# A change to a kernel

A Trainium2 kernel in Tile. Each change is traced through the code before it is run; then its result is given, and at the end why.

## The kernel

This version passes the check below.

~~~python
import math
from contextlib import ExitStack
import concourse.bass as bass
import concourse.tile as tile
from concourse import mybir
from concourse.bass import ts
from concourse.masks import make_identity
from concourse._compat import with_exitstack
F32 = mybir.dt.float32
U32 = mybir.dt.uint32
U8 = mybir.dt.uint8
AF = mybir.ActivationFunctionType
ALU = mybir.AluOpType
AX = mybir.AxisListType
P = 128
EPS = 1e-5
NEG = 1e30
SCALING = 2.0
@with_exitstack
def kernel_body(
    ctx: ExitStack,
    tc: tile.TileContext,
    x: bass.AP,
    mem: bass.AP,
    mask: bass.AP,
    w_t: bass.AP,
    ar_t: bass.AP,
    lb: bass.AP,
    out: bass.AP,
):
    nc = tc.nc
    B, S, D = x.shape
    M = mem.shape[1]
    O = w_t.shape[1]
    ER = lb.shape[0]
    E = ar_t.shape[1] - ER
    R = ER // E
    KD = D // P
    HB = 512
    NH = O // HB
    NT = B * S // P
    TPB = S // P
    QD = D // 4
    NB = 32
    xf = x.rearrange("b s d -> (b s) d")
    of = out.rearrange("b s d -> (b s) d")
    memf = mem.rearrange("b m d -> (b m) d")
    NP = NT // 2
    PPB = TPB // 2
    KH = KD // 2
    ON_PE = 2
    const = ctx.enter_context(tc.tile_pool(name="const", bufs=1))
    xpool = ctx.enter_context(tc.tile_pool(name="xpool", bufs=5))
    spool = ctx.enter_context(tc.tile_pool(name="spool", bufs=4))
    wide = ctx.enter_context(tc.tile_pool(name="wide", bufs=2))
    sums = ctx.enter_context(tc.tile_pool(name="sums", bufs=1))
    memp = ctx.enter_context(tc.tile_pool(name="memp", bufs=2))
    small = ctx.enter_context(tc.tile_pool(name="small", bufs=3))
    dram = ctx.enter_context(tc.tile_pool(name="dram", bufs=3, space=bass.MemoryType.DRAM))
    ps_at = ctx.enter_context(tc.tile_pool(name="ps_at", bufs=1, space=bass.MemoryType.PSUM))
    ps_rt = ctx.enter_context(tc.tile_pool(name="ps_rt", bufs=1, space=bass.MemoryType.PSUM))
    ps_ro = ctx.enter_context(tc.tile_pool(name="ps_ro", bufs=1, space=bass.MemoryType.PSUM))
    ps_po = ctx.enter_context(tc.tile_pool(name="ps_po", bufs=3, space=bass.MemoryType.PSUM))
    ps_ch = ctx.enter_context(tc.tile_pool(name="ps_ch", bufs=1, space=bass.MemoryType.PSUM))
    def load_blocked(dst, rows):
        v = rows.rearrange("(t i) d -> i t d", i=NB)
        for q in range(4):
            nc.sync.dma_start(
                out=dst[q * NB : (q + 1) * NB], in_=v[:, :, q * QD : (q + 1) * QD]
            )
    def transpose_blocked(dst, src):
        nc.vector.transpose(
            dst.rearrange("p k (t i) -> p t k i", i=NB),
            src.rearrange("p t (k i) -> p t k i", i=NB),
        )
    xts, xss = {}, {}
    def load_x(u: int):
        rows = xf[2 * u * P : (2 * u + 2) * P, :]
        xss[u] = []
        for r in range(2 if u >= ON_PE else 0):
            xs = spool.tile([P, 4, QD], F32, tag="xs", name=f"xs_{u}_{r}")
            load_blocked(xs, rows[r * P : (r + 1) * P, :])
            xss[u].append(xs)
        xt = xpool.tile([P, 2, D], F32, tag="xt", name=f"xt_{u}")
        v = rows.rearrange("(j p) d -> p j d", p=P)
        if u:
            nc.sync.dma_start(out=xt, in_=v)
        else:
            for r in range(2):
                nc.sync.dma_start(out=xt[:, r, :], in_=v[:, r, :])
        xts[u] = xt
    mems = {}
    def load_mem(b: int):
        m = memp.tile([2 * M, D], F32, tag="mem", name=f"mem_{b}")
        for h in range(2):
            nc.sync.dma_start(out=m[h * M : (h + 1) * M, :], in_=mem[b])
        mems[b] = m
    mask_u8 = const.tile([P, B * M], U8, name="mask_u8")
    nc.sync.dma_start(
        out=mask_u8, in_=mask.rearrange("b m -> (b m)").partition_broadcast(P)
    )
    load_mem(0)
    load_x(0)
    art_sb = const.tile([P, KD, ER + E], F32, name="art_sb")
    art_v = ar_t.rearrange("(q k i) c -> q i k c", q=4, i=NB)
    wt_v = w_t.rearrange("(q k i) o -> q i k o", q=4, i=NB)
    load_x(1)
    for q in range(4):
        nc.sync.dma_start(out=art_sb[q * NB : (q + 1) * NB, :, :], in_=art_v[q])
    blk = {}
    lb_sb = const.tile([ER, O], F32, name="lb_sb")
    for kh, oh in ((0, 0), (1, 0), (0, 1), (1, 1)):
        w = const.tile([P, KH, HB], F32, name=f"w{kh + 1}{oh + 1}")
        for q in range(4):
            nc.sync.dma_start(
                out=w[q * NB : (q + 1) * NB, :, :],
                in_=wt_v[q][:, kh * KH : (kh + 1) * KH, ts(oh, HB)],
            )
        blk[kh + 1, oh + 1] = w
        if (kh, oh) == (1, 0):
            nc.sync.dma_start(out=lb_sb, in_=lb)
    ident = const.tile([P, P], F32, name="ident")
    make_identity(nc, ident)
    eps_sb = const.tile([P, 2], F32, name="eps_sb")
    nc.gpsimd.memset(eps_sb[:, 0:1], EPS)
    nc.gpsimd.memset(eps_sb[:, 1:2], EPS * D)
    iota_e = const.tile([P, 2, E], F32, name="iota_e")
    for e in range(E):
        nc.gpsimd.memset(iota_e[:, :, e : e + 1], float(e))
    bias = const.tile([P, B, M], F32, name="bias")
    nc.vector.tensor_copy(bias.rearrange("p b m -> p (b m)"), mask_u8)
    valid = const.tile([P, B], F32, name="valid")
    nc.vector.tensor_reduce(valid, bias, AX.X, ALU.max)
    nc.vector.tensor_scalar(bias, bias, NEG, -NEG, ALU.mult, ALU.add)
    nc.vector.tensor_scalar(lb_sb, lb_sb, SCALING, None, ALU.mult)
    def row_stats(mv, src, name: str, parts: int = P):
        st = small.tile([P, D // HB, 6], F32, tag="st", name=f"st_{name}", bufs=4)
        for c in range(D // HB):
            nc.vector.bn_stats(st[:parts, c, :], src[:, ts(c, HB)])
        nc.vector.bn_aggr(mv, st[:parts])
    def layernorm_stats(u: int, name: str, by: float):
        mv = small.tile([P, 2, 2], F32, tag="mv_" + name, name=f"mv_{name}{u}")
        for r in range(2):
            row_stats(mv[:, r, :], xts[u][:, r, :], f"{name}{u}_{r}")
        std = small.tile([P, 2, 1], F32, tag="std_" + name, name=f"std_{name}{u}")
        e = eps_sb[:, 0:1] if by == 1 else eps_sb[:, 1:2]
        nc.scalar.activation(std, mv[:, :, 1:2], AF.Sqrt, bias=e, scale=float(by))
        rstd = small.tile([P, 2, 1], F32, tag="rstd_" + name, name=f"rstd_{name}{u}")
        nc.vector.reciprocal(rstd, std)
        return mv, rstd
    mem_ts = {}
    def transpose_pe(dst, src, name: str):
        for c in range(KD // 4):
            tr = ps_po.tile([P, 4, P], F32, tag="po", name=f"tr_{name}_{c}")
            for i in range(4):
                nc.tensor.transpose(tr[:, i, :], src[:, ts(4 * c + i, P)], ident)
            nc.scalar.copy(dst[:, 4 * c : 4 * c + 4, :], tr)
    def blocked(src):
        return src.rearrange("p (q k i) -> p k q i", q=4, i=NB)
    def prepare_mem(b: int):
        m = mems[b]
        mv = small.tile([P, 2], F32, tag="mv_mem", name=f"mv_mem_{b}")
        row_stats(mv[:M], m[:M], f"mem_{b}", M)
        for chunks in (True, False) if b == 0 else (True,):
            mc = wide.tile([P, D], F32, tag="xT", name=f"memc_{b}_{chunks}")
            nc.vector.tensor_scalar(
                mc[:M].rearrange("p (k q i) -> p k q i", q=4, i=NB) if chunks else mc[:M],
                blocked(m[:M]) if chunks else m[:M],
                mv[:M, 0:1],
                None,
                ALU.subtract,
            )
            mt = memp.tile([P, KD, M], F32, tag="memT", name=f"memT_{b}_{chunks}")
            tr = ps_at.tile([P, KD, M], F32, tag="at", name=f"trm_{b}_{chunks}")
            for k in range(KD):
                nc.tensor.transpose(tr[:, k, :], mc[:M, ts(k, P)], ident[:M, :M])
            nc.scalar.copy(mt, tr)
            mem_ts[b, chunks] = mt
        nc.gpsimd.tensor_scalar(m, m, valid[:, b : b + 1], None, ALU.mult)
    x_ts, scs, sts, ps, pts, mvs, hds, hss = {}, {}, {}, {}, {}, {}, {}, {}
    def att_turn(u: int):
        x_ts[u] = []
        for r in range(2):
            t = wide.tile([P, KD, P], F32, tag="xT", name=f"xT_{u}_{r}")
            if u < ON_PE:
                transpose_pe(t, xts[u][:, r, :], f"x{u}_{r}")
            else:
                transpose_blocked(t, xss[u][r])
            x_ts[u].append(t)
        sts[u] = layernorm_stats(u, "att", D)[1]
    def att_scores(u: int):
        mt = mem_ts[u // PPB, u >= ON_PE]
        sct = ps_at.tile([2 * M, P], F32, tag="at", name=f"sct_{u}")
        for k in range(KD):
            for r in range(2):
                nc.tensor.matmul(
                    sct[r * M : (r + 1) * M, :],
                    mt[:, k, :],
                    x_ts[u][r][:, k, :],
                    start=(k == 0),
                    stop=(k == KD - 1),
                )
        scs[u] = small.tile([2 * M, P], F32, tag="tp", name=f"scts_{u}")
        nc.scalar.copy(scs[u], sct)
    def att_softmax(u: int):
        b, rstd = u // PPB, sts.pop(u)
        sc = ps_at.tile([P, 2, M], F32, tag="at", name=f"sc_{u}")
        nc.tensor.transpose(sc.rearrange("p j m -> p (j m)"), scs.pop(u), ident)
        s = small.tile([P, 2, M], F32, tag="s", name=f"s_{u}")
        for r in range(2):
            nc.vector.scalar_tensor_tensor(
                s[:, r, :], sc[:, r, :], rstd[:, r, :], bias[:, b, :], ALU.mult, ALU.add
            )
        mx = small.tile([P, 2], F32, tag="mx", name=f"mx_{u}")
        nc.vector.tensor_reduce(mx, s, AX.X, ALU.max, negate=True)
        den = small.tile([P, 2], F32, tag="den", name=f"den_{u}")
        for r in range(2):
            nc.scalar.activation(
                s[:, r, :], s[:, r, :], AF.Exp, bias=mx[:, r : r + 1],
                accum_out=den[:, r : r + 1],
            )
        rden = small.tile([P, 2], F32, tag="rden", name=f"rden_{u}")
        nc.vector.reciprocal(rden, den)
        nc.vector.tensor_tensor(s, s, rden.unsqueeze(2).to_broadcast([P, 2, M]), ALU.mult)
        ps[u] = s
    def att_turn_p(u: int):
        ptp = ps_at.tile([2 * M, P], F32, tag="at", name=f"ptp_{u}")
        nc.tensor.transpose(ptp, ps.pop(u).rearrange("p j m -> p (j m)"), ident)
        pts[u] = small.tile([2 * M, P], F32, tag="tp", name=f"pt_{u}")
        nc.scalar.copy(pts[u], ptp)
    def att_readout(u: int, c: int):
        m = mems[u // PPB]
        ro = ps_ro.tile([P, 2, HB], F32, tag="ro", name=f"ro_{u}_{c}")
        for r in range(2):
            rows = slice(r * M, (r + 1) * M)
            nc.tensor.matmul(
                ro[:, r, :], pts[u][rows, :], m[rows, ts(c, HB)], start=True, stop=True
            )
        xc = xts[u][:, :, ts(c, HB)]
        nc.vector.tensor_tensor(xc, ro, xc, ALU.add)
    def att_norm(u: int):
        xt = xts[u]
        mv, rstd = layernorm_stats(u, "ffn", 1)
        hss[u] = []
        if u >= ON_PE:
            hds[u] = dram.tile([2 * P, D], F32, tag="hd", name=f"hd_{u}")
        for r in range(2):
            h = wide.tile([P, D], F32, tag="h", name=f"h_{u}_{r}")
            nc.vector.tensor_scalar(
                h.rearrange("p (k q i) -> p k q i", q=4, i=NB) if u < ON_PE else h,
                blocked(xt[:, r, :]) if u < ON_PE else xt[:, r, :],
                mv[:, r, 0:1],
                rstd[:, r, :],
                ALU.subtract,
                ALU.mult,
            )
            if u < ON_PE:
                hss[u].append(h)
            else:
                nc.sync.dma_start(out=hds[u][r * P : (r + 1) * P, :], in_=h)
    hts, axls, wes, axwts, sms = {}, {}, {}, {}, {}
    def rt_load(u: int):
        for r in range(2 if u >= ON_PE else 0):
            hsw = wide.tile([P, D], F32, tag="hs", name=f"hs_{u}_{r}")
            hs = hsw.rearrange("p (t c) -> p t c", t=4)
            load_blocked(hs, hds[u][r * P : (r + 1) * P, :])
            hss[u].append(hs)
    def rt_turn(u: int):
        hts[u] = []
        for r in range(2):
            h_t = wide.tile([P, KD, P], F32, tag="hT", name=f"hT_{u}_{r}", bufs=6)
            if u < ON_PE:
                transpose_pe(h_t, hss[u][r], f"h{u}_{r}")
            else:
                transpose_blocked(h_t, hss[u][r])
            hts[u].append(h_t)
    def rt_low_rank(u: int):
        axls[u] = small.tile([P, 2, ER + E], F32, tag="axl", name=f"axl_{u}")
        pa = ps_rt.tile([P, 2, ER + E], F32, tag="rt", name=f"pa_{u}")
        for r in range(2):
            for k in range(KD):
                nc.tensor.matmul(
                    pa[:, r, :], hts[u][r][:, k, :], art_sb[:, k, :],
                    start=(k == 0), stop=(k == KD - 1),
                )
        nc.scalar.copy(axls[u], pa)
    def rt_top(u: int):
        axl = axls[u]
        top = small.tile([P, 2, 8], F32, tag="top", name=f"top_{u}")
        idx = small.tile([P, 2, 8], U32, tag="idx", name=f"idx_{u}")
        for r in range(2):
            lg = axl[:, r, ER : ER + E]
            nc.vector.max(top[:, r, :], lg)
            nc.vector.max_index(idx[:, r, :], top[:, r, :], lg)
        idf = small.tile([P, 2, 2], F32, tag="idf", name=f"idf_{u}")
        nc.vector.tensor_copy(idf, idx[:, :, 0:2])
        dl = small.tile([P, 2, 1], F32, tag="dl", name=f"dl_{u}")
        nc.vector.tensor_tensor(dl, top[:, :, 1:2], top[:, :, 0:1], ALU.subtract)
        e2 = small.tile([P, 2, 1], F32, tag="e2", name=f"e2_{u}")
        nc.scalar.activation(e2, dl, AF.Exp)
        w1 = small.tile([P, 2, 1], F32, tag="w1", name=f"w1_{u}")
        nc.vector.tensor_scalar(w1, e2, 1.0, None, ALU.add)
        nc.vector.reciprocal(w1, w1)
        w2 = small.tile([P, 2, 1], F32, tag="w2", name=f"w2_{u}")
        nc.vector.tensor_tensor(w2, w1, e2, ALU.mult)
        we = small.tile([P, 2, E], F32, tag="we", name=f"we_{u}")
        we2 = small.tile([P, 2, E], F32, tag="we2", name=f"we2_{u}")
        for t, i, w in ((we, 0, w1), (we2, 1, w2)):
            nc.vector.tensor_tensor(
                t, iota_e, idf[:, :, i : i + 1].to_broadcast([P, 2, E]), ALU.is_equal
            )
            nc.vector.tensor_tensor(t, t, w.to_broadcast([P, 2, E]), ALU.mult)
        nc.vector.tensor_tensor(we, we, we2, ALU.add)
        for r in range(2):
            ax_e = axl[:, r, :ER].rearrange("p (e r) -> p e r", r=R)
            nc.vector.tensor_tensor(
                ax_e, ax_e, we[:, r, :].unsqueeze(2).to_broadcast([P, E, R]), ALU.mult
            )
    def rt_turn_low_rank(u: int):
        axl = axls.pop(u)
        trw = ps_rt.tile([ER, 2, P], F32, tag="rt", name=f"trw_{u}")
        for r in range(2):
            nc.tensor.transpose(trw[:, r, :], axl[:, r, :ER], ident)
        axwts[u] = small.tile([ER, 2, P], F32, tag="axwt", name=f"axwt_{u}")
        nc.scalar.copy(axwts[u], trw)
    def rt_sums(u: int):
        a11, a12 = hts[u][0][:, :KH, :], hts[u][0][:, KH:, :]
        a21, a22 = hts[u][1][:, :KH, :], hts[u][1][:, KH:, :]
        s1, s2, s3, s4 = [
            sums.tile([P, KH, P], F32, tag=f"s{i}", name=f"s{i}_{u}") for i in range(1, 5)
        ]
        for o, x1, x2, op in (
            (s1, a21, a22, ALU.add),
            (s2, s1, a11, ALU.subtract),
            (s3, a11, a21, ALU.subtract),
            (s4, a12, s2, ALU.subtract),
        ):
            nc.vector.tensor_tensor(o, x1, x2, op)
        sms[u] = s1, s2, s3, s4
    def stage(u: int):
        xt, axwt = xts[u], axwts.pop(u)
        top_t, bot_t = hts.pop(u)
        a11, a12, a22 = top_t[:, :KH, :], top_t[:, KH:, :], bot_t[:, KH:, :]
        s1, s2, s3, s4 = sms.pop(u)
        rows = of[2 * u * P : (2 * u + 2) * P, :]
        rt, at = u + 1 < NP, u + 2 < NP
        def block(bank, a, w, start: bool):
            for k in range(KH):
                nc.tensor.matmul(
                    bank, a[:, k, :], w[:, k, :], start=(start and k == 0),
                    stop=(k == KH - 1), skip_group_check=True,
                )
        def lora(bank, r: int, c: int):
            nc.tensor.matmul(
                bank, axwt[:, r, :], lb_sb[:, ts(c, HB)], start=False, stop=True,
                skip_group_check=True,
            )
        def add(bank, r: int, c: int):
            xc = xt[:, r, ts(c, HB)]
            nc.vector.tensor_tensor(xc, bank, xc, ALU.add)
        def bank_of(i: int):
            return ps_po.tile([P, HB], F32, tag="po", name=f"po_{u}_{i}")
        if rt:
            rt_load(u + 1)
        if u + 3 < NP:
            load_x(u + 3)
            b = (u + 3) // PPB
            if b not in mems:
                load_mem(b)
        if at:
            att_scores(u + 2)
        chain = ps_ch.tile([P, HB], F32, tag="ch", name=f"ch_{u}")
        block(chain, a11, w11, True)
        add(chain, 0, 0)
        if at:
            att_softmax(u + 2)
        if rt:
            rt_turn(u + 1)
        b2 = bank_of(2)
        block(b2, a12, w21, True)
        lora(b2, 0, 0)
        add(b2, 0, 0)
        block(chain, s2, t2, False)
        add(chain, 0, 1)
        if at:
            att_turn_p(u + 2)
        b5 = bank_of(5)
        block(b5, s1, t1, True)
        add(b5, 1, 1)
        if at:
            att_readout(u + 2, 0)
        if rt:
            rt_low_rank(u + 1)
        block(chain, s3, t3, False)
        add(chain, 1, 0)
        if at:
            att_readout(u + 2, 1)
        if rt:
            rt_top(u + 1)
        block(b5, s4, w22, False)
        lora(b5, 0, 1)
        add(b5, 0, 1)
        nc.sync.dma_start(out=rows[:P, :], in_=xt[:, 0, :])
        lora(chain, 1, 1)
        add(chain, 1, 1)
        if at:
            att_norm(u + 2)
        if rt:
            rt_turn_low_rank(u + 1)
            rt_sums(u + 1)
        b4 = bank_of(4)
        block(b4, a22, t4, True)
        lora(b4, 1, 0)
        add(b4, 1, 0)
        nc.sync.dma_start(out=rows[P:, :], in_=xt[:, 1, :])
        if u + 3 < NP:
            b = (u + 3) // PPB
            if (b, True) not in mem_ts:
                prepare_mem(b)
            att_turn(u + 3)
    def attention(u: int):
        att_scores(u)
        att_softmax(u)
        att_turn_p(u)
        for c in range(D // HB):
            att_readout(u, c)
        att_norm(u)
    prepare_mem(0)
    att_turn(0)
    attention(0)
    rt_turn(0)
    rt_low_rank(0)
    rt_top(0)
    rt_turn_low_rank(0)
    rt_sums(0)
    w11, w21, w22, w12 = blk[1, 1], blk[2, 1], blk[2, 2], blk[1, 2]
    t2, t3, t4 = [const.tile([P, KH, HB], F32, name=f"t{i}") for i in (2, 3, 4)]
    t1 = w12
    for o, x1, x2, op in (
        (t3, w22, w12, ALU.subtract),
        (t2, t3, w11, ALU.add),
        (t1, w12, w11, ALU.subtract),
        (t4, w21, t2, ALU.subtract),
    ):
        for k in range(KH):
            nc.vector.tensor_tensor(o[:, k, :], x1[:, k, :], x2[:, k, :], op)
    att_turn(1)
    attention(1)
    load_x(2)
    att_turn(2)
    for u in range(NP):
        stage(u)
_OUT_SHAPE = (8, 1024, 1024)
def kernel(**inputs):
    import numpy as _np
    import concourse.bacc as _bacc
    import concourse.tile as _tile
    from concourse import mybir as _mybir
    from concourse.bass_utils import run_bass_kernel_spmd as _run
    lora_a = _np.asarray(inputs["L0_ffn_lora_A"])
    lora_b = _np.asarray(inputs["L0_ffn_lora_B"])
    n_e, n_r, d_in = lora_a.shape
    router = _np.asarray(inputs["L0_ffn_router_w"])
    laid_out = {
        "x": _np.asarray(inputs["x"]),
        "ctx": _np.asarray(inputs["ctx_2048"]),
        "mask": _np.asarray(inputs["mask_BxS2_bk0"]),
        "w_t": _np.asarray(inputs["L0_ffn_weight"]).T,
        "ar_t": _np.concatenate([lora_a.reshape(n_e * n_r, d_in), router], axis=0).T,
        "lb": lora_b.transpose(0, 2, 1).reshape(n_e * n_r, lora_b.shape[1]),
    }
    nc = _bacc.Bacc("TRN2", target_bir_lowering=False, num_devices=1)
    arrays, args = {}, []
    for name, a in laid_out.items():
        a = _np.ascontiguousarray(a)
        arrays[f"in_{name}_dram"] = a
        args.append(
            nc.dram_tensor(
                f"in_{name}_dram", a.shape, _mybir.dt.from_np(a.dtype), kind="ExternalInput"
            ).ap()
        )
    args.append(
        nc.dram_tensor("out_0_dram", _OUT_SHAPE, _mybir.dt.float32, kind="ExternalOutput").ap()
    )
    with _tile.TileContext(nc) as tc:
        kernel_body(tc, *args)
    r = _run(nc, [arrays], core_ids=[0])
    return r.results[0]["out_0_dram"]
~~~

## The check

Each version is built for the chip and then run in the instruction-level simulator with its race detector on. The run must end, and the outputs must be finite and agree with the reference within bounds. A version can fail by a data race, a semaphore race, a deadlock, NaN or inf, wrong values, a read of memory that it has not written, or a refusal by the build. The simulator fills memory that was never written with NaN and refuses most reads of bytes that still belong to an earlier tile. Tile gives a tile its slot at its first write; tiles of one tag take their slots in the order in which the code first writes them, while other ready work may be reordered; a deadlock over slots is found when the kernel is built.

## Change 1, to the kernel above

~~~diff
--- before.py
+++ after.py
@@ -48,7 +48,7 @@
     NP = NT // 2
     PPB = TPB // 2
     KH = KD // 2
-    ON_PE = 2
+    ON_PE = 1
     const = ctx.enter_context(tc.tile_pool(name="const", bufs=1))
     xpool = ctx.enter_context(tc.tile_pool(name="xpool", bufs=5))
     spool = ctx.enter_context(tc.tile_pool(name="spool", bufs=4))
@@ -58,9 +58,8 @@
     small = ctx.enter_context(tc.tile_pool(name="small", bufs=3))
     dram = ctx.enter_context(tc.tile_pool(name="dram", bufs=3, space=bass.MemoryType.DRAM))
     ps_at = ctx.enter_context(tc.tile_pool(name="ps_at", bufs=1, space=bass.MemoryType.PSUM))
-    ps_rt = ctx.enter_context(tc.tile_pool(name="ps_rt", bufs=1, space=bass.MemoryType.PSUM))
     ps_ro = ctx.enter_context(tc.tile_pool(name="ps_ro", bufs=1, space=bass.MemoryType.PSUM))
-    ps_po = ctx.enter_context(tc.tile_pool(name="ps_po", bufs=3, space=bass.MemoryType.PSUM))
+    ps_po = ctx.enter_context(tc.tile_pool(name="ps_po", bufs=2, space=bass.MemoryType.PSUM))
     ps_ch = ctx.enter_context(tc.tile_pool(name="ps_ch", bufs=1, space=bass.MemoryType.PSUM))
     def load_blocked(dst, rows):
         v = rows.rearrange("(t i) d -> i t d", i=NB)
@@ -90,26 +89,16 @@
                 nc.sync.dma_start(out=xt[:, r, :], in_=v[:, r, :])
         xts[u] = xt
     mems = {}
-    def load_mem(b: int):
-        m = memp.tile([2 * M, D], F32, tag="mem", name=f"mem_{b}")
-        for h in range(2):
-            nc.sync.dma_start(out=m[h * M : (h + 1) * M, :], in_=mem[b])
-        mems[b] = m
-    mask_u8 = const.tile([P, B * M], U8, name="mask_u8")
-    nc.sync.dma_start(
-        out=mask_u8, in_=mask.rearrange("b m -> (b m)").partition_broadcast(P)
-    )
-    load_mem(0)
-    load_x(0)
+    def load_mem(b: int, halves=(0, 1)):
+        if b not in mems:
+            mems[b] = memp.tile([2 * M, D], F32, tag="mem", name=f"mem_{b}")
+        for h in halves:
+            nc.sync.dma_start(out=mems[b][h * M : (h + 1) * M, :], in_=mem[b])
     art_sb = const.tile([P, KD, ER + E], F32, name="art_sb")
     art_v = ar_t.rearrange("(q k i) c -> q i k c", q=4, i=NB)
     wt_v = w_t.rearrange("(q k i) o -> q i k o", q=4, i=NB)
-    load_x(1)
-    for q in range(4):
-        nc.sync.dma_start(out=art_sb[q * NB : (q + 1) * NB, :, :], in_=art_v[q])
     blk = {}
-    lb_sb = const.tile([ER, O], F32, name="lb_sb")
-    for kh, oh in ((0, 0), (1, 0), (0, 1), (1, 1)):
+    def load_w(kh: int, oh: int):
         w = const.tile([P, KH, HB], F32, name=f"w{kh + 1}{oh + 1}")
         for q in range(4):
             nc.sync.dma_start(
@@ -117,8 +106,22 @@
                 in_=wt_v[q][:, kh * KH : (kh + 1) * KH, ts(oh, HB)],
             )
         blk[kh + 1, oh + 1] = w
-        if (kh, oh) == (1, 0):
-            nc.sync.dma_start(out=lb_sb, in_=lb)
+    load_x(0)
+    load_mem(0, (0,))
+    mask_u8 = const.tile([P, B * M], U8, name="mask_u8")
+    nc.sync.dma_start(
+        out=mask_u8, in_=mask.rearrange("b m -> (b m)").partition_broadcast(P)
+    )
+    load_mem(0, (1,))
+    for q in range(4):
+        nc.sync.dma_start(out=art_sb[q * NB : (q + 1) * NB, :, :], in_=art_v[q])
+    load_w(0, 0)
+    load_x(1)
+    load_w(1, 0)
+    load_w(0, 1)
+    load_w(1, 1)
+    lb_sb = const.tile([ER, O], F32, name="lb_sb")
+    nc.sync.dma_start(out=lb_sb, in_=lb)
     ident = const.tile([P, P], F32, name="ident")
     make_identity(nc, ident)
     eps_sb = const.tile([P, 2], F32, name="eps_sb")
@@ -157,26 +160,43 @@
             nc.scalar.copy(dst[:, 4 * c : 4 * c + 4, :], tr)
     def blocked(src):
         return src.rearrange("p (q k i) -> p k q i", q=4, i=NB)
-    def prepare_mem(b: int):
+    mcs = {}
+    def centre_mem(b: int, chunks: bool):
         m = mems[b]
-        mv = small.tile([P, 2], F32, tag="mv_mem", name=f"mv_mem_{b}")
-        row_stats(mv[:M], m[:M], f"mem_{b}", M)
-        for chunks in (True, False) if b == 0 else (True,):
-            mc = wide.tile([P, D], F32, tag="xT", name=f"memc_{b}_{chunks}")
-            nc.vector.tensor_scalar(
-                mc[:M].rearrange("p (k q i) -> p k q i", q=4, i=NB) if chunks else mc[:M],
-                blocked(m[:M]) if chunks else m[:M],
-                mv[:M, 0:1],
-                None,
-                ALU.subtract,
-            )
-            mt = memp.tile([P, KD, M], F32, tag="memT", name=f"memT_{b}_{chunks}")
-            tr = ps_at.tile([P, KD, M], F32, tag="at", name=f"trm_{b}_{chunks}")
-            for k in range(KD):
-                nc.tensor.transpose(tr[:, k, :], mc[:M, ts(k, P)], ident[:M, :M])
-            nc.scalar.copy(mt, tr)
-            mem_ts[b, chunks] = mt
-        nc.gpsimd.tensor_scalar(m, m, valid[:, b : b + 1], None, ALU.mult)
+        if (b, "mv") not in mcs:
+            mv = small.tile([P, 2], F32, tag="mv_mem", name=f"mv_mem_{b}")
+            row_stats(mv[:M], m[:M], f"mem_{b}", M)
+            mcs[b, "mv"] = mv
+        mc = wide.tile([P, D], F32, tag="xT", name=f"memc_{b}_{chunks}")
+        nc.vector.tensor_scalar(
+            mc[:M].rearrange("p (k q i) -> p k q i", q=4, i=NB) if chunks else mc[:M],
+            blocked(m[:M]) if chunks else m[:M],
+            mcs[b, "mv"][:M, 0:1],
+            None,
+            ALU.subtract,
+        )
+        return mc
+    def void_mem(b: int):
+        nc.scalar.activation(mems[b], mems[b], AF.Identity, scale=valid[:, b : b + 1])
+    def turn_mem_pe(b: int, chunks: bool):
+        mc = centre_mem(b, chunks)
+        mt = memp.tile([P, KD, M], F32, tag="memT", name=f"memT_{b}_{chunks}")
+        tr = ps_at.tile([P, KD, M], F32, tag="at", name=f"trm_{b}_{chunks}")
+        for k in range(KD):
+            nc.tensor.transpose(tr[:, k, :], mc[:M, ts(k, P)], ident[:M, :M])
+        nc.scalar.copy(mt, tr)
+        mem_ts[b, chunks] = mt
+    def send_mem(b: int):
+        mc = centre_mem(b, False)
+        mcs[b] = dram.tile([M, D], F32, tag="md", name=f"md_{b}", bufs=2)
+        nc.sync.dma_start(out=mcs[b], in_=mc[:M])
+        void_mem(b)
+    def turn_mem(b: int):
+        ms = memp.tile([P, M // NB, QD], F32, tag="ms", name=f"ms_{b}", bufs=1)
+        load_blocked(ms, mcs[b])
+        mt = memp.tile([P, KD, M], F32, tag="memT", name=f"memT_{b}_True")
+        transpose_blocked(mt, ms)
+        mem_ts[b, True] = mt
     x_ts, scs, sts, ps, pts, mvs, hds, hss = {}, {}, {}, {}, {}, {}, {}, {}
     def att_turn(u: int):
         x_ts[u] = []
@@ -228,16 +248,18 @@
         nc.tensor.transpose(ptp, ps.pop(u).rearrange("p j m -> p (j m)"), ident)
         pts[u] = small.tile([2 * M, P], F32, tag="tp", name=f"pt_{u}")
         nc.scalar.copy(pts[u], ptp)
-    def att_readout(u: int, c: int):
+    def att_readout(u: int):
         m = mems[u // PPB]
-        ro = ps_ro.tile([P, 2, HB], F32, tag="ro", name=f"ro_{u}_{c}")
-        for r in range(2):
-            rows = slice(r * M, (r + 1) * M)
-            nc.tensor.matmul(
-                ro[:, r, :], pts[u][rows, :], m[rows, ts(c, HB)], start=True, stop=True
-            )
-        xc = xts[u][:, :, ts(c, HB)]
-        nc.vector.tensor_tensor(xc, ro, xc, ALU.add)
+        ro = ps_ro.tile([P, NH, 2, HB], F32, tag="ro", name=f"ro_{u}")
+        for c in range(NH):
+            for r in range(2):
+                rows = slice(r * M, (r + 1) * M)
+                nc.tensor.matmul(
+                    ro[:, c, r, :], pts[u][rows, :], m[rows, ts(c, HB)], start=True, stop=True
+                )
+        for c in range(NH):
+            xc = xts[u][:, :, ts(c, HB)]
+            nc.vector.tensor_tensor(xc, ro[:, c], xc, ALU.add)
     def att_norm(u: int):
         xt = xts[u]
         mv, rstd = layernorm_stats(u, "ffn", 1)
@@ -276,7 +298,7 @@
             hts[u].append(h_t)
     def rt_low_rank(u: int):
         axls[u] = small.tile([P, 2, ER + E], F32, tag="axl", name=f"axl_{u}")
-        pa = ps_rt.tile([P, 2, ER + E], F32, tag="rt", name=f"pa_{u}")
+        pa = ps_at.tile([P, 2, ER + E], F32, tag="at", name=f"pa_{u}")
         for r in range(2):
             for k in range(KD):
                 nc.tensor.matmul(
@@ -318,7 +340,7 @@
             )
     def rt_turn_low_rank(u: int):
         axl = axls.pop(u)
-        trw = ps_rt.tile([ER, 2, P], F32, tag="rt", name=f"trw_{u}")
+        trw = ps_at.tile([ER, 2, P], F32, tag="at", name=f"trw_{u}")
         for r in range(2):
             nc.tensor.transpose(trw[:, r, :], axl[:, r, :ER], ident)
         axwts[u] = small.tile([ER, 2, P], F32, tag="axwt", name=f"axwt_{u}")
@@ -364,9 +386,8 @@
             rt_load(u + 1)
         if u + 3 < NP:
             load_x(u + 3)
-            b = (u + 3) // PPB
-            if b not in mems:
-                load_mem(b)
+        if (u + 4) % PPB == 0 and u + 4 < NP:
+            load_mem((u + 4) // PPB)
         if at:
             att_scores(u + 2)
         chain = ps_ch.tile([P, HB], F32, tag="ch", name=f"ch_{u}")
@@ -388,13 +409,15 @@
         block(b5, s1, t1, True)
         add(b5, 1, 1)
         if at:
-            att_readout(u + 2, 0)
+            att_readout(u + 2)
         if rt:
             rt_low_rank(u + 1)
         block(chain, s3, t3, False)
         add(chain, 1, 0)
-        if at:
-            att_readout(u + 2, 1)
+        if (u + 4) % PPB == 0 and u + 4 < NP:
+            send_mem((u + 4) // PPB)
+        if (u + 3) % PPB == 0 and u + 3 < NP:
+            turn_mem((u + 3) // PPB)
         if rt:
             rt_top(u + 1)
         block(b5, s4, w22, False)
@@ -403,6 +426,8 @@
         nc.sync.dma_start(out=rows[:P, :], in_=xt[:, 0, :])
         lora(chain, 1, 1)
         add(chain, 1, 1)
+        if u == NP - 1:
+            nc.sync.dma_start(out=rows[P:, HB:], in_=xt[:, 1, HB:])
         if at:
             att_norm(u + 2)
         if rt:
@@ -412,27 +437,29 @@
         block(b4, a22, t4, True)
         lora(b4, 1, 0)
         add(b4, 1, 0)
-        nc.sync.dma_start(out=rows[P:, :], in_=xt[:, 1, :])
+        nc.sync.dma_start(
+            out=rows[P:, :HB] if u == NP - 1 else rows[P:, :],
+            in_=xt[:, 1, :HB] if u == NP - 1 else xt[:, 1, :],
+        )
         if u + 3 < NP:
-            b = (u + 3) // PPB
-            if (b, True) not in mem_ts:
-                prepare_mem(b)
             att_turn(u + 3)
     def attention(u: int):
         att_scores(u)
         att_softmax(u)
         att_turn_p(u)
-        for c in range(D // HB):
-            att_readout(u, c)
+        att_readout(u)
         att_norm(u)
-    prepare_mem(0)
     att_turn(0)
+    turn_mem_pe(0, False)
+    void_mem(0)
     attention(0)
     rt_turn(0)
+    rt_sums(0)
     rt_low_rank(0)
     rt_top(0)
     rt_turn_low_rank(0)
-    rt_sums(0)
+    turn_mem_pe(0, True)
+    att_turn(1)
     w11, w21, w22, w12 = blk[1, 1], blk[2, 1], blk[2, 2], blk[1, 2]
     t2, t3, t4 = [const.tile([P, KH, HB], F32, name=f"t{i}") for i in (2, 3, 4)]
     t1 = w12
@@ -444,7 +471,6 @@
     ):
         for k in range(KH):
             nc.vector.tensor_tensor(o[:, k, :], x1[:, k, :], x2[:, k, :], op)
-    att_turn(1)
     attention(1)
     load_x(2)
     att_turn(2)
~~~

### Trace

1. The hunks, in order.
- `ON_PE` 2→1: pair 1 takes the blocked path. Touches `xs`, `xT`, `hd`, `hs` and the `mem_ts` key.
- Pool `ps_rt` removed, `ps_po` bufs 3→2.
- `load_mem` takes `halves`; loads reordered; `load_w` factored out.
- `prepare_mem` split into `centre_mem`, `void_mem` (ScalarE), `turn_mem_pe`, `send_mem`, `turn_mem`. New tags `md` (DRAM, bufs 2) and `ms` (SBUF, bufs 1).
- `att_readout` does both halves into one `ro` tile `[P, NH, 2, HB]`.
- `pa` and `trw` move to `ps_at`, tag `at`.
- Stage: `load_mem`/`send_mem` at (u+4)%PPB==0, `turn_mem` at (u+3)%PPB==0; last output split by columns.
- Prologue: `att_turn(0)`, `turn_mem_pe(0, False)`, `void_mem(0)`, `attention(0)`, ..., `turn_mem_pe(0, True)`, `att_turn(1)`.

2. Shapes. `_OUT_SHAPE` is (8, 1024, 1024), so B=8, S=1024, D=O=1024, KD=8, KH=4, NH=2, NP=32, PPB=4. The `ident` transpose of `[2 * M, P]` gives M=64. ER and E are not printed; ER ≤ 128 as a partition count.

3. PSUM. `at`: `[P, 8, 64]` fp32 is 2 KiB, 1 bank. `ro`: 2·2·512·4 = 8 KiB, 4 banks. `po` 2, `ch` 1. The sum is 8 of 8, so it fits. Each matmul writes `ro[:, c, r, :]`, exactly one bank. The four groups use `start=True` in different banks, so no has_written bits are shared.

4. SBUF, near the limit, with ER=128 and E=8 assumed. const: 512+4352+4096+32768+512+32+64+2048+32+24576 = 68992. xpool 40960, spool 16384, wide 24576+24576, sums 8192, memp 8192+4096+2048 = 14336. small: st 256, six statistics tags 576, mv_mem 96, tp 1536, s 1536, mx/den/rden 288, axl 3264, top/idx 384, idf 96, dl/e2/w1/w2 384, we/we2 384, axwt 3072 = 11872. Total 209888 against about 212,800: about 2,900 bytes remain under that assumption.

5. Data path of pair 0 with `False`: `x_ts[0]` comes from `transpose_pe`, chunk c holding columns `ts(c, P)`. `memc_0_False` is plain and transposed by `ts(k, P)`, so the feature order agrees. Key `(0, 0 >= 1)` = `(0, False)` is set by `turn_mem_pe(0, False)` before `attention(0)`.

6. Slots of the tag `xT` in `wide`, bufs=2, with no override on any tile of that tag. First writes in code order:
- `att_turn(0)`: `xT_0_0` (slot 0), `xT_0_1` (slot 1), both by `transpose_pe`.
- `turn_mem_pe(0, False)` → `centre_mem`: `mc = wide.tile([P, D], F32, tag="xT", name=f"memc_{b}_{chunks}")`, the third tile, which needs slot 0 back.
Can `xT_0_0` be released by then? Its readers are the matmuls of `att_scores(0)`, `x_ts[u][r][:, k, :]`, for k=0..7. `layernorm_stats` reads `xts`, not this tile, so it holds nothing. Those matmuls come after, inside `attention(0)`.

7. Do those matmuls need the waiting tile? They take `mt[:, k, :]` with `mt = mem_ts[0, False]`, written by `nc.scalar.copy(mt, tr)`. `tr` is written by transposes of `mc[:M, ts(k, P)]`. `mc` is written by the `tensor_scalar` that waits for the slot.
The chain is: write of `memc_0_False` waits for release of `xT_0_0`; release waits for `att_scores(0)`; `att_scores(0)` waits for `memT_0_False`; that waits for `memc_0_False`. It is a closed cycle. Could reordering help? No: tiles of one tag are first written in code order, so `memc_0_False` cannot go ahead of `xT_0_0`. Slot 1 does not help either, as `xT_0_1` is read by the same `att_scores(0)` matmuls (r=1). In the earlier order `prepare_mem(0)` came first, and its `memc` tiles were released by their own transposes.

8. Remaining places. `turn_mem_pe(0, True)` centres `mems[0]` after `void_mem(0)`. With valid=1 the data is unchanged; with valid=0, `bias` is -1e30 for every column and swallows the finite score, while the readout uses zeros. No value changes.

9. `void_mem`: Identity with `scale=valid[:, b : b + 1]`, a `[128,1]` operand. The ScalarE page of the Trainium skill allows scale as a per-partition pointer, so it is legal. Both halves are loaded before it.

10. `turn_mem`: `ms` is `[128, 2, 256]`; `load_blocked` of 64 rows gives i=32, t=2, which matches. The transposed view is `[P, 2, 8, 32]` on both sides. Feature q·256+k·32+j lands on partition q·32+j, chunk k, the same as blocked x. `send_mem(1)` runs at u=0, `turn_mem(1)` at u=1, `att_scores(4)` at u=2: written before read. In a stage, `send_mem`'s `xT` tile follows `att_scores(u + 2)`, so no cycle arises there. At u=28, u+4=32 is not below NP, so there is no extra load.

11. `mem` slots: `mems[2]` at u=4 reuses that of `mems[0]`, last read by `att_readout(3)` at u=1. `at` with one slot: `sct`, `sc`, `ptp`, `pa`, `trw` are each copied or read out before the next is needed. `po` with two slots: `b2` is drained before `b4` is written. `spool`: `xs_1`, `xs_2` fill four slots and `xs_3` follows `att_turn(1)`.

12. Last stage: `rows[P:, HB:]` leaves after the final `add(chain, 1, 1)`, and `rows[P:, :HB]` after `add(b4, 1, 0)`. Columns are covered once, after their last writers.

13. Weighing: the only fault found is the slot cycle over `xT` in the prologue. It holds on every schedule and is met while the kernel is built, before any value is computed. The margin of step 4 depends on ER and E, but lies close to the earlier use (+2048 bytes), so a space refusal is less likely. The forecast is a deadlock.

Verdict before the run: it deadlocks (chance of passing: 3 in 100).

### Result

The version deadlocked.

~~~text
DeadlockException: Deadlock detected!
Tile memc_0_False_204 (needed by I-205, InstTensorScalarPtr from kernel.py::171) is waiting for a slot of tag 'xT' of pool 'wide' (bufs=2); all of that tag's slots are held by xT_0_0_160, xT_0_1_173.
Tile xs_3_0_513 (needed by I-514, InstDMACopy from kernel.py::67) is waiting for a slot of tag 'xs' of pool 'spool' (bufs=4); all of that tag's slots are held by xs_1_0_108, xs_1_1_113, xs_2_0_474, xs_2_1_479.
Tile xt_5_963 (needed by I-964, InstDMACopy from kernel.py::86) is waiting for a slot of tag 'xt' of pool 'xpool' (bufs=5); all of that tag's slots are held by xt_0_91, xt_1_118, xt_2_484, xt_3_523, xt_4_746.
Tile mem_2_1385 (needed by I-1386, InstDMACopy from kernel.py::96) is waiting for a slot of tag 'mem' of pool 'memp' (bufs=2); all of that tag's slots are held by mem_0_94, mem_1_525.
If the tiles on a line above must be live at the same time, raise bufs= for their tag or give some of them another tag.
  line 511, in kernel: with _tile.TileContext(nc) as tc:
~~~

## Trying a fix

Steps 6 and 7 found this fault: `memc_0_False_204` at line 171 waits for a slot of `xT`, whose two are held by `xT_0_0_160` and `xT_0_1_173`. `turn_mem_pe(0, False)` must precede `att_turn(0)`, since SBUF has little room for another slot.

~~~diff
--- before.py
+++ after.py
@@ -450,6 +450,6 @@
         att_readout(u)
         att_norm(u)
+    turn_mem_pe(0, False)
     att_turn(0)
-    turn_mem_pe(0, False)
     void_mem(0)
     attention(0)
~~~

`memc_0_False` now takes its slot first and is released by its own transposes, so both `xT_0` tiles can be live for `att_scores(0)`. The later `memc` tiles follow the scores that free their slots. Slot counts and space totals do not change, and `void_mem(0)` still follows the centring. The remaining risk is a fault that the build failure hid, in the SBUF margin or the DRAM round trip of `md`; recounting found none. Chance of passing: 90 in 100.

The patched version passed the check.

The pass confirms that the swap removes the slot cycle in the checker; the patched version was not run on a chip. It cures the fault but gives up turning both of pair 0's x tiles before the memory rows arrive: `xT_0_1` now waits for the slot of `memc_0_False`. "must precede" is too strong: tag `h` has equal-sized slots that are free in the prologue, an untested place. The room in SBUF rests on ER=128 and E=8.

## Why change 1 failed

The rule that decides the case is in the checker's description: a tile gets its slot at its first write, and tiles of one tag are first written in the order of the code. When tiles ahead of it hold all the slots of its tag, at least one of them must therefore be releasable without the later tile; here the release of both needed it. In the first kernel `prepare_mem(0)` ran before `att_turn(0)`, and each `memc` tile was released by its own transposes.

On a chip. The build stops while the instructions are being ordered, so no program exists and nothing reaches a chip.

The trace in hindsight. Steps 6 and 7 decided it and hold: the message names the holders and the waiting tile, and the code shows the closing dependency through `memT_0_False`, which the message does not print. Step 4 recounts to 209888 bytes with about 2,900 left, but rests on the assumed ER=128 and E=8. The patched version has the same tiles and tags and passed, so the space doubt is settled for the build. The same pass bears out, in the simulator, the checks of `void_mem`, `turn_mem`, the shared `at` slot and the split output. Step 10's remark on `send_mem` also holds in the patched version, where its tile still has the tag `xT` and follows `att_scores(u + 2)`.

To carry over. When code that writes tiles of a shared tag is reordered, list the first writes of that tag in code order. For each tile that finds all the slots held, check that one of the holders can be released without it.
